# Rescheduling the record scatters of the last groups on the GpSimd queue

A Trainium2 kernel in raw Bass, reviewed for correctness before it was run.

## The reference

~~~python
import numpy as np
import jax
import jax.numpy as jnp
def _softmax(x, axis=-1):
    return jax.nn.softmax(x, axis=axis)
def _gelu(x):
    return jax.nn.gelu(x, approximate=True)
def _silu(x):
    return jax.nn.silu(x)
def _sigmoid(x):
    return jax.nn.sigmoid(x)
def _layernorm(x, axis=-1, eps=1e-05):
    m = jnp.mean(x, axis=axis, keepdims=True)
    v = jnp.var(x, axis=axis, keepdims=True)
    return (x - m) / jnp.sqrt(v + eps)
def _scatter_add(tgt, idx, src, axis=0):
    return tgt.at[idx].add(src)
def _segment_sum(src, seg, n):
    return jax.ops.segment_sum(src, seg, n)
kernel_name = 'mk_flamingo_gated_d1_seqx_r8_84c938'
def setup_inputs(seed: int=0):
    np.random.seed(seed)
    _w = jnp.asarray
    def _rec_inputs():
        import jax
        import jax.numpy as jnp
        _rk = jax.random.key(seed)
        x = -0.0002928 + 1 * jax.random.normal(jax.random.fold_in(_rk, 1), (32, 128, 128), jnp.float32)
        _lenS = 128 - jax.random.randint(jax.random.fold_in(_rk, 7), (32,), 0, max(1, 128 // 4) + 1, jnp.int32)
        _lenS2 = 128 - jax.random.randint(jax.random.fold_in(_rk, 8), (32,), 0, max(1, 128 // 4) + 1, jnp.int32)
        _ctx_1024P = jax.random.normal(jax.random.fold_in(_rk, 11), (32, 16, 128), jnp.float32)
        _ctx_1024c = jax.random.dirichlet(jax.random.fold_in(_rk, 511), 0.3 * jnp.ones((16,), jnp.float32), (32, 128))
        _ctx_1024t = jnp.einsum('bsk,bkd->bsd', _ctx_1024c, _ctx_1024P)
        _ctx_1024t = _ctx_1024t * jax.lax.rsqrt(jnp.mean(jnp.square(_ctx_1024t)) + 1e-12) * 0.953939
        ctx_1024 = -1.39393e-06 + 0.999914 * (_ctx_1024t + 0.3 * jax.random.normal(jax.random.fold_in(_rk, 611), (32, 128, 128), jnp.float32))
        _g = jax.random.normal(jax.random.fold_in(_rk, 9001), (2, 1), jnp.float32)
        _g = jnp.sign(_g) * jnp.maximum(jnp.abs(_g), 1.0) + (_g == 0) * 1.0
        g_xattn = _g[0]
        g_ffn = _g[1]
        return (x, ctx_1024, g_xattn, g_ffn)
    x, ctx_1024, g_xattn, g_ffn = _rec_inputs()
    def _L0_xattn_setup():
        import jax, jax.numpy as jnp
        import numpy as np
        DIM = 128
        HEADS = 16
        HEAD_DIM = DIM // HEADS
        SCALE = HEAD_DIM ** (-0.5)
        B, N, S = (2, 256, 256)
        def _slice_head(x, W_qkv, b_qkv, idx):
            b, l, _ = x.shape
            qkv = (x @ W_qkv + b_qkv).reshape(b, l, 3, HEADS, HEAD_DIM)
            return jnp.transpose(qkv[:, :, idx], (0, 2, 1, 3))
        key = jax.random.key(seed)
        ks = jax.random.split(key, 5)
        return {'query': jax.random.normal(ks[0], (B, N, DIM), dtype=jnp.float32), 'key': jax.random.normal(ks[1], (B, S, DIM), dtype=jnp.float32), 'value': jax.random.normal(ks[2], (B, S, DIM), dtype=jnp.float32), 'W_qkv': jax.random.normal(ks[3], (DIM, 3 * DIM), dtype=jnp.float32) * DIM ** (-0.5), 'b_qkv': jnp.zeros((3 * DIM,), dtype=jnp.float32), 'W_out': jax.random.normal(ks[4], (DIM, DIM), dtype=jnp.float32) * DIM ** (-0.5), 'b_out': jnp.zeros((DIM,), dtype=jnp.float32)}
    _L0_xattn_all = _L0_xattn_setup()
    _L0_xattn_in = {k: v for k, v in _L0_xattn_all.items() if k in ('W_qkv', 'b_qkv', 'W_out', 'b_out')}
    del _L0_xattn_all
    def _L0_ffn_setup():
        import jax, jax.numpy as jnp
        import numpy as np
        def _moe_forward(x, Wg, W1, b1, W2, b2):
            B, S, H = x.shape
            E = Wg.shape[1]
            tokens = x.reshape(-1, H)
            T = tokens.shape[0]
            C = -(-T // E)
            logits = tokens @ Wg
            gates = jax.nn.softmax(logits, axis=-1)
            idx = jnp.argmax(gates, axis=1)
            mask1 = jax.nn.one_hot(idx, E, dtype=gates.dtype)
            locations1 = jnp.cumsum(mask1, axis=0) - 1.0
            mask1 = mask1 * (locations1 < C).astype(gates.dtype)
            loc_s = jnp.sum(locations1 * mask1, axis=1).astype(jnp.int32)
            gates1 = jnp.sum(gates * mask1, axis=1)
            loc_oh = jax.nn.one_hot(loc_s, C, dtype=gates.dtype)
            dispatch = mask1[:, :, None] * loc_oh[:, None, :]
            combine = gates1[:, None, None] * dispatch
            expert_in = jnp.einsum('tec,th->ech', dispatch, tokens)
            hidden = jax.nn.relu(jnp.einsum('ech,ehf->ecf', expert_in, W1) + b1[:, None, :])
            expert_out = jnp.einsum('ecf,efh->ech', hidden, W2) + b2[:, None, :]
            out = jnp.einsum('tec,ech->th', combine, expert_out)
            return out.reshape(B, S, H)
        key = jax.random.key(seed)
        ks = jax.random.split(key, 6)
        B, S, H, F, E = (4, 256, 128, 512, 8)
        x = jax.random.normal(ks[0], (B, S, H), dtype=jnp.float32)
        Wg = jax.random.normal(ks[1], (H, E), dtype=jnp.float32) * (1.0 / np.sqrt(H))
        W1 = jax.random.normal(ks[2], (E, H, F), dtype=jnp.float32) * (1.0 / np.sqrt(H))
        b1 = jnp.zeros((E, F), dtype=jnp.float32)
        W2 = jax.random.normal(ks[3], (E, F, H), dtype=jnp.float32) * (1.0 / np.sqrt(F))
        b2 = jnp.zeros((E, H), dtype=jnp.float32)
        return {'x': x, 'Wg': Wg, 'W1': W1, 'b1': b1, 'W2': W2, 'b2': b2}
    _L0_ffn_all = _L0_ffn_setup()
    _L0_ffn_in = {k: v for k, v in _L0_ffn_all.items() if k in ('Wg', 'W1', 'b1', 'W2', 'b2')}
    del _L0_ffn_all
    return {'x': x, 'ctx_1024': ctx_1024, 'g_xattn': g_xattn, 'g_ffn': g_ffn, 'L0_xattn_W_qkv': _L0_xattn_in['W_qkv'], 'L0_xattn_b_qkv': _L0_xattn_in['b_qkv'], 'L0_xattn_W_out': _L0_xattn_in['W_out'], 'L0_xattn_b_out': _L0_xattn_in['b_out'], 'L0_ffn_Wg': _L0_ffn_in['Wg'], 'L0_ffn_W1': _L0_ffn_in['W1'], 'L0_ffn_b1': _L0_ffn_in['b1'], 'L0_ffn_W2': _L0_ffn_in['W2'], 'L0_ffn_b2': _L0_ffn_in['b2']}
def reference(x, ctx_1024, g_xattn, g_ffn, L0_xattn_W_qkv, L0_xattn_b_qkv, L0_xattn_W_out, L0_xattn_b_out, L0_ffn_Wg, L0_ffn_W1, L0_ffn_b1, L0_ffn_W2, L0_ffn_b2):
    import jax
    import jax.numpy as jnp
    def _L0_xattn_ref(query, key, value, W_qkv, b_qkv, W_out, b_out):
        import jax, jax.numpy as jnp
        import numpy as np
        DIM = 128
        HEADS = 16
        HEAD_DIM = DIM // HEADS
        SCALE = HEAD_DIM ** (-0.5)
        B, N, S = (2, 256, 256)
        def _slice_head(x, W_qkv, b_qkv, idx):
            b, l, _ = x.shape
            qkv = (x @ W_qkv + b_qkv).reshape(b, l, 3, HEADS, HEAD_DIM)
            return jnp.transpose(qkv[:, :, idx], (0, 2, 1, 3))
        q = _slice_head(query, W_qkv, b_qkv, 0)
        k = _slice_head(key, W_qkv, b_qkv, 1)
        v = _slice_head(value, W_qkv, b_qkv, 2)
        attn = jnp.einsum('bhnd,bhsd->bhns', q, k) * SCALE
        attn = jax.nn.softmax(attn, axis=-1)
        out = jnp.einsum('bhns,bhsd->bhnd', attn, v)
        out = jnp.transpose(out, (0, 2, 1, 3)).reshape(query.shape[0], query.shape[1], DIM)
        return out @ W_out + b_out
    def _L0_ffn_ref(x, Wg, W1, b1, W2, b2):
        import jax, jax.numpy as jnp
        import numpy as np
        def _moe_forward(x, Wg, W1, b1, W2, b2):
            B, S, H = x.shape
            E = Wg.shape[1]
            tokens = x.reshape(-1, H)
            T = tokens.shape[0]
            C = -(-T // E)
            logits = tokens @ Wg
            gates = jax.nn.softmax(logits, axis=-1)
            idx = jnp.argmax(gates, axis=1)
            mask1 = jax.nn.one_hot(idx, E, dtype=gates.dtype)
            locations1 = jnp.cumsum(mask1, axis=0) - 1.0
            mask1 = mask1 * (locations1 < C).astype(gates.dtype)
            loc_s = jnp.sum(locations1 * mask1, axis=1).astype(jnp.int32)
            gates1 = jnp.sum(gates * mask1, axis=1)
            loc_oh = jax.nn.one_hot(loc_s, C, dtype=gates.dtype)
            dispatch = mask1[:, :, None] * loc_oh[:, None, :]
            combine = gates1[:, None, None] * dispatch
            expert_in = jnp.einsum('tec,th->ech', dispatch, tokens)
            hidden = jax.nn.relu(jnp.einsum('ech,ehf->ecf', expert_in, W1) + b1[:, None, :])
            expert_out = jnp.einsum('ecf,efh->ech', hidden, W2) + b2[:, None, :]
            out = jnp.einsum('tec,ech->th', combine, expert_out)
            return out.reshape(B, S, H)
        return _moe_forward(x, Wg, W1, b1, W2, b2)
    x = x + jnp.tanh(g_xattn[0]) * _L0_xattn_ref(_layernorm(x, axis=-1), ctx_1024, ctx_1024, L0_xattn_W_qkv, L0_xattn_b_qkv, L0_xattn_W_out, L0_xattn_b_out)
    x = x + jnp.tanh(g_ffn[0]) * _L0_ffn_ref(_layernorm(x, axis=-1), L0_ffn_Wg, L0_ffn_W1, L0_ffn_b1, L0_ffn_W2, L0_ffn_b2)
    return x
_drawn_inputs = setup_inputs
def setup_inputs(seed=0):
    import zlib
    import numpy as np
    out = dict(_drawn_inputs(seed))
    spreads = {'L0_xattn_b_qkv': (0.0, 0.1),
     'L0_xattn_b_out': (0.0, 0.1),
     'L0_ffn_b1': (0.0, 0.36),
     'L0_ffn_b2': (0.0, 0.1)}
    factors = {}
    for name, (base, spread) in spreads.items():
        noise = np.random.default_rng([zlib.crc32(name.encode()), seed]).standard_normal(out[name].shape)
        drawn = base * np.exp(spread * noise) if base else spread * noise
        out[name] = jnp.asarray(drawn.astype(out[name].dtype))
    for name, factor in factors.items():
        out[name] = (out[name] * factor).astype(out[name].dtype)
    return out
~~~

## The kernel before

This version passed the check below.

Parts that the change does not touch are left out, as marked.

~~~python
import struct
from contextlib import ExitStack
import concourse.bass as bass
from concourse import mybir
F32 = mybir.dt.float32
BF16 = mybir.dt.bfloat16
U32 = mybir.dt.uint32
ALU = mybir.AluOpType
ACT = mybir.ActivationFunctionType
AX = mybir.AxisListType
P = 128
GB = 4
EPS = 1e-5
Q_PARTS = (0, 0, 0, 1, 1, 2)
K_PARTS = (0, 1, 2, 0, 1, 0)
REC = 2 * P + 2
ONES_B = struct.unpack("<f", struct.pack("<I", 0x3F803F80))[0]
def flamingo_kernel(nc, x, ctx_in, g_xattn, g_ffn, w_qkv, b_qkv, w_out, b_out, wg, w1, b1, w2, b2, consts, out):
    B, L, D = x.shape
    E, _, F = w1.shape
    T = B * L
    CAP = -(-T // E)
    DE = D + E
    HEADS = 16
    HD = D // HEADS
    HV = 32
    SCALE = float(HD) ** -0.5
    NG = B // GB
    GT = GB * L
    SLOTS = len(Q_PARTS)
    HALF = P // 2
    HH = HEADS // 2
    KR = HALF - 2
    FC = F // P
    ET = CAP // P
    NONE = 2 * T
    FIRST, LAST = -8, 4 * (NG - 1) + 11
    assert L == P and D == P and CAP == 4 * P and F == 4 * P and E == 8
    with ExitStack() as ctx:
        def sb(name, shape, dt=F32):
            return ctx.enter_context(nc.sbuf_tensor(name, shape, dt))
        def ps(name, banks=2):
            return ctx.enter_context(nc.psum_tensor(name, [P, banks, 512], F32))
        def sem(name):
            return ctx.enter_context(nc.semaphore(name))
        def sem2(name):
            return [sem(name + "0"), sem(name + "1")]
        rec_dram = nc.dram_tensor("rec_dram", (T, REC), F32).ap()
        S = ps("S")
        TS = ps("TS")
        O = ps("O", 1)
        M = ps("M", 1)
        X = ps("X")
# ... lines 54 to 136 left out
        s_zero, s_vset, s_tanh, s_pset, s_gain = sem("s_zero"), sem("s_vset"), sem("s_tanh"), sem("s_pset"), sem("s_gain")
        x_in = [sem(f"x_in{i}") for i in range(NG)]
        c_in, m_in = sem2("c_in"), sem2("m_in")
        q_in, k_in = [sem(f"q_in{i}") for i in range(3)], [sem(f"k_in{i}") for i in range(3)]
# ... lines 141 to 153 left out
        a_xn = sem("a_xn")
        v_rl, v_on, v_x1, v_st2, v_mv2, g_xn2 = sem("v_rl"), sem("v_on"), sem("v_x1"), sem("v_st2"), sem("v_mv2"), sem("g_xn2")
        v_lraw, v_ldif, v_route, v_mask, v_pos, v_place, v_slot = (sem("v_lraw"), sem("v_ldif"), sem("v_route"), sem("v_mask"),
                                                                sem("v_pos"), sem("v_place"), sem("v_slot"))
# ... lines 158 to 170 left out
        rec_v = rec_dram.rearrange("(e t p) c -> e p t c", t=ET, p=P)
        def is_batch(n):
            return 0 <= n < B
        def is_group(g):
            return 0 <= g < NG
        BATCH_TASKS = ("m", "at", "back", "oT")
        def x_tasks(c):
# ... lines 178 to 185 left out
            bank2 = [("m", c - 1), ("back", c - 4), ("oT", c - 4)]
            ok = lambda t: t is not None and (is_batch(t[1]) if t[0] in BATCH_TASKS else is_group(t[1]))
            return [[t for t in bank if ok(t)] for bank in (bank0, bank1, bank2)]
        before = {}
# ... lines 190 to 195 left out
        emptied = {"v": v_v, "cT": a_cT, "k": a_kf, "xl": v_xl, "pos": v_pos, "xT": a_xT, "q": a_qf,
                   "m": v_m, "at": v_x1, "back": v_on, "oT": a_oT}
        m_out = M[0:HEADS, 0, 0:P]
        back_out = M[:, 0, 0:2 * L]
# ... lines 200 to 216 left out
        ZEROED = 8
# ... lines 218 to 224 left out
        def _(sp):
# ... lines 226 to 249 left out
            def pack(H, lo, hi):
# ... lines 251 to 259 left out
                for i in range(lo, hi):
                    side, s = pieces[i]
                    part = (K_PARTS if side == "k" else Q_PARTS)[s]
                    if i % SLOTS == 0:
                        sp.wait_ge(a_k if side == "k" else a_q, H + 1)
                    elif part == 1:
                        sp.wait_ge(k_rest if side == "k" else q_rest, H + 1)
                    elif part == 2:
                        sp.wait_ge(k_split if side == "k" else q_split, H + 1)
                    dst = (kp if side == "k" else qp)[H % 3][s:P:HD, :, :]
                    src = parts[side == "k"][H % 2][:, part, :]
                    sp.dma_start(dst, src).then_inc((k_in if side == "k" else q_in)[H % 3], 16)
            def step(c):
                j, g = c % GB, c // GB
                loads, stores = j == 0 and is_group(g + 2), j == 0 and is_group(g - 2)
                if is_batch(c - 1):
                    n, p = c - 1, (c - 1) % 2
                    G = n // GB
                    t0 = (n % GB) * L
                    for i in range(2):
                        sp.wait_ge((a_m, v_m)[i], c)
                        sp.dma_start(qp[G % 3][KR + i:P:HALF, :, t0:t0 + L], mrow[p][:, i, :]).then_inc(m_in[p], 16)
                if is_group(g + 1):
                    if g + 1 == 0:
                        if j == 2:
                            pack(0, 0, 2 * SLOTS)
                    elif j < 3:
                        pack(g + 1, 4 * j, 4 * j + 4)
                if stores:
                    sp.wait_ge(v_x1, GB * (g - 2) + GB)
                    sl = bass.ds((g - 2) * GB, GB)
                    sp.dma_start(out_v[:, sl, :], rec[(g - 2) % 3][:, :, D:2 * D]).then_inc(x1_out[(g - 2) % 3], 16)
# ... lines 292 to 295 left out
                if c == -8:
                    late_loads()
                if j == 1 and 2 <= g + 3 < NG:
                    rows = slice((g + 3) * GB, (g + 4) * GB)
                    sp.dma_start(x_sb[:, rows, 0:D], x_v[:, rows, :]).then_inc(x_in[g + 3], 16)
# ... lines 301 to 312 left out
            for p in range(3):
                sp.wait_ge(sent[p], zeros_sent(p) + 16 * GB * len(range(p, NG, 3)))
            for e in range(2):
                load_xe(e)
# ... lines 317 to 330 left out
            for p in range(3):
                sp.wait_ge(x1_out[p], 16 * len(range(p, NG, 3)))
            for p in range(2):
                sp.wait_ge(fin_out[p], 16 * ET * (E // 2))
        @block.tensor
        def _(pe):
            def group_task(name, idx):
                bank_free(pe, name, idx)
                if name == "cT":
# ... lines 340 to 344 left out
                    mm.then_inc(p_cT, 1)
                elif name == "xT":
                    pe.wait_ge(a_xn, idx + 1)
                    for k in range(GB):
                        mm = nc.tensor.transpose(X[:, 0, k * L:(k + 1) * L], xn[:, k, :], ident)
                    mm.then_inc(p_xT, 1)
                elif name == "k":
                    pe.wait_ge(a_cT, idx + 1)
                    if idx == 0:
                        pe.wait_ge(s_vset, 1)
                    nc.tensor.matmul(X[:, 1, :], wk_dh[:], cT[idx % 2][:], start=True, stop=True).then_inc(p_k, 1)
                elif name == "q":
                    pe.wait_ge(a_xT, idx + 1)
                    nc.tensor.matmul(X[:, 0, :], wq_dh[:], xnT[idx % 2][:], start=True, stop=True).then_inc(p_q, 1)
                elif name == "v":
                    for k in range(GB):
                        mm = nc.tensor.matmul(X[:, 1, k * L:(k + 1) * L], cT[idx % 2][:, k * L:(k + 1) * L],
                                              wqkv[:, 2 * D:3 * D], start=True, stop=True)
                    mm.then_inc(p_v, 1)
                elif name == "xl":
                    if idx == 0:
                        pe.wait_ge(v_wgc, 1)
# ... lines 367 to 369 left out
                    mm.then_inc(p_xl, 1)
                elif name == "pos":
                    pe.wait_ge(v_mask, idx + 1)
                    nc.tensor.matmul(X[:, 1, 0:GB * E], before_b[:], mask[:].rearrange("p k e -> p (k e)"), start=True, stop=False)
# ... lines 374 to 422 left out
            def step(c):
# ... lines 424 to 426 left out
                at_q = {0: [t for t in groups if t[0] in ("v", "cT") or t[0] == "k" and j == 3], 1: [],
                        2: [t for t in groups if t[0] in ("xT", "q", "xl") or t[0] == "k" and j == 2],
                        3: [t for t in groups if t[0] == "pos"]}
                if is_batch(c):
                    scores(c, 0)
                if is_batch(c - 2):
                    shifted(c - 2, 0)
                if is_batch(c - 1):
                    bank_free(pe, "m", c - 1)
                    pe.wait_ge(v_red, 4 * c)
                    nc.tensor.transpose(m_out, negm[(c - 1) % 2][:], ident).then_inc(p_m, 1)
                for t in at_q[0]:
                    group_task(t[0], t[1])
                if is_batch(c - 5):
                    bank_free(pe, "at", c - 5)
                    pe.wait_ge(a_oT, c - 4)
                    nc.tensor.matmul(X[:, 0, 0:DE], onT[(c - 5) % 2][:], wout_g[:], start=True, stop=True).then_inc(p_at, 1)
                if is_batch(c - 3):
                    values(c - 3, 0, 0)
                if is_batch(c - 4):
                    bank_free(pe, "back", c - 4)
                    pe.wait_ge(a_O, c - 3)
                    for u in range(2):
                        mm = nc.tensor.transpose(back_out[:, u * L:(u + 1) * L], oraw[(c - 4) % 2][:, u * L:(u + 1) * L], ident)
                    mm.then_inc(p_back, 1)
                if is_batch(c - 3):
                    values(c - 3, 0, 1)
                if is_batch(c):
                    scores(c, 1)
                if is_batch(c - 2):
                    shifted(c - 2, 1)
                for t in at_q[2]:
                    group_task(t[0], t[1])
                if is_batch(c - 3):
                    values(c - 3, 1, 0)
                for t in at_q[3]:
                    group_task(t[0], t[1])
                if is_batch(c - 4):
                    bank_free(pe, "oT", c - 4)
                    pe.wait_ge(v_on, c - 3)
                    nc.tensor.transpose(oT_out, on[(c - 4) % 2][:], ident).then_inc(p_oT, 1)
                if is_batch(c - 3):
                    values(c - 3, 1, 1)
                if c == -6:
# ... lines 471 to 523 left out
        def _(act):
# ... lines 525 to 551 left out
            def step(c):
                j, g = c % GB, c // GB
                if is_batch(c - 4):
                    n = c - 4
                    act.wait_ge(p_O, n + 1)
                    if n >= 2:
                        act.wait_ge(p_back, n - 1)
                    nc.scalar.activation(oraw[n % 2][:], o_out, ACT.Copy).then_inc(a_O, 1)
                if is_batch(c - 2):
                    exps(c - 2, 0, 0)
                if is_batch(c - 1):
                    n = c - 1
                    act.wait_ge(p_m, n + 1)
                    if n >= 2:
                        act.wait_ge(m_in[n % 2], 32 * (n // 2))
                    nc.scalar.activation(mrow[n % 2][:, 0, :], m_out, ACT.Copy).then_inc(a_m, 1)
                if is_batch(c - 2):
                    exps(c - 2, 0, 1)
                if j == (2 if g + 2 else 1) and is_group(g + 2):
                    H = g + 2
# ... lines 572 to 575 left out
                if c == -6:
                    act.wait_ge(s_bias, 64)
                if j == (3 if g + 2 else 2) and is_group(g + 2):
                    proj(1, g + 2)
                    if g + 2 == 0:
                        first_part(1, 0)
                if j == 2 and is_group(g + 2) and g + 2 != 0:
                    normed1(g + 2, (2, 3)).then_inc(a_xn, 1)
                if c == -5:
                    act.wait_ge(s_vset, 2)
                if c == -4:
                    act.wait_ge(s_gain, 32)
                    nc.scalar.activation(tg[:], gains[:], ACT.Tanh).then_inc(s_tanh, 1)
                if j == 1 and is_group(g + 2) and g + 2 >= 2:
                    normed1(g + 2, (0, 1))
                if is_batch(c - 2):
                    exps(c - 2, 1, 0)
                    exps(c - 2, 1, 1)
                if j == 2 and is_group(g + 2):
                    H = g + 2
# ... lines 596 to 598 left out
                    nc.scalar.activation(xnT[H % 2][:], X[:, 0, :], ACT.Copy).then_inc(a_xT, 1)
                if j == 3 and is_group(g + 2):
                    proj(0, g + 2)
                if j == 3 and is_group(g + 2) and g + 2 != 0:
                    first_part(1, g + 2)
                if j == 3 and is_group(g + 2):
                    first_part(0, g + 2)
                if is_batch(c - 4):
                    n = c - 4
                    act.wait_ge(p_oT, n + 1)
# ... lines 609 to 611 left out
                if j == 1 and g + 2 == 0:
                    normed1(0, (0, 1, 2, 3)).then_inc(a_xn, 1)
                elif c == -3:
                    normed1(1, (0, 1))
                if j == 1 and is_group(g - 2):
                    G = g - 2
# ... lines 618 to 641 left out
        def _(dve):
            V = nc.vector
# ... lines 644 to 670 left out
            def residual(n):
# ... lines 672 to 674 left out
                if n % GB == 0 and G >= 3:
                    dve.wait_ge(sent[G % 3], zeros_sent(G % 3) + 16 * GB * (G // 3))
                    dve.wait_ge(x1_out[G % 3], 16 * (G // 3))
                V.tensor_tensor(row1, X[:, 0, 0:DE], x_sb[:, n, :], ALU.add).then_inc(v_x1, 1)
                dve.wait_ge(v_x1, n + 1)
                V.bn_stats(st2[:, n % GB, :], row1[:, 0:D]).then_inc(v_st2, 1)
            def moments2(G):
# ... lines 682 to 723 left out
            ROUTE = 4
            def route(G):
                def done(i):
                    dve.wait_ge(v_route, ROUTE * G + i)
                lgs = rec[G % 3][:, :, 2 * D:2 * D + E]
                dve.wait_ge(v_x1, GB * G + GB)
                if G >= 1:
                    dve.wait_ge(v_slot, G)
# ... lines 732 to 743 left out
            def scaled(G):
                dve.wait_ge(v_lraw, G + 1)
                dve.wait_ge(g_rs2, G + 1)
                V.tensor_tensor(ldif[:], ldif[:], rs2[:, 1, :].unsqueeze(2).broadcast_to([P, GB, E]), ALU.mult).then_inc(v_ldif, 1)
            PLACE = 2
            def positions(G):
                dve.wait_ge(p_pos, G + 1)
                V.tensor_tensor(at_e[:].rearrange("p k e -> p (k e)"), X[:, 1, 0:GB * E],
                                mask[:].rearrange("p k e -> p (k e)"), ALU.mult).then_inc(v_pos, 1)
            def place(G):
                def done(i):
                    dve.wait_ge(v_place, PLACE * G + i)
                dve.wait_ge(v_pos, G + 1)
                dve.wait_ge(a_lexp, G + 1)
                V.tensor_reduce(loc[:], at_e[:], AX.X, ALU.add)
                V.tensor_reduce(lsum[:], lexp[:], AX.X, ALU.add).then_inc(v_place, 1)
                V.tensor_copy(rec[G % 3][:, :, 2 * D + 1], token_code[:, bass.ds(G * GB, GB)])
                done(1)
                V.tensor_scalar(over[:], loc[:], float(CAP), float(NONE), ALU.is_ge, ALU.mult)
                V.scalar_tensor_tensor(base[:], choice[:], float(CAP), loc[:], ALU.mult, ALU.add).then_inc(v_place, 1)
                V.reciprocal(rec[G % 3][:, :, 2 * D], lsum[:])
                done(2)
                V.tensor_tensor(slot[G % 3][:], base[:], over[:], ALU.add).then_inc(v_slot, 1)
            def ones_in(i):
                V.memset(kp[i][:].rearrange("p h n -> p (h n)").bitcast(F32), ONES_B).then_inc(v_pad, 1)
            def weights():
                dve.wait_ge(s_wqkv, 16)
                V.tensor_copy(wk_dh[:].rearrange("p (a d h) -> p a d h", a=2, d=HD),
                              wqkv[:, D:2 * D].rearrange("p (a h d) -> p a d h", a=2, d=HD))
                V.tensor_copy(wq_dh[:].rearrange("p (a d h) -> p a d h", a=2, d=HD),
                              wqkv[:, 0:D].rearrange("p (a h d) -> p a d h", a=2, d=HD)).then_inc(s_vset, 1)
            def step(c):
                j, g = c % GB, c // GB
                if j == 2 and is_group(g - 2):
                    positions(g - 2)
                if is_batch(c):
                    top(c, 0)
                if is_batch(c - 1):
                    lower_part(c - 1)
                if j == 1 and is_group(g):
                    value_rows(g)
                if is_batch(c - 5):
                    residual(c - 5)
                if is_batch(c - 4):
                    normalise(c - 4)
                if j == 0 and is_group(g - 2):
                    moments2(g - 2)
                if c == -7:
                    gathered1(0)
                if c == -7:
                    weights()
                if j == 1 and is_group(g + 2) and g + 2 >= 2:
                    offset1(g + 2)
                if is_batch(c):
                    top(c, 1)
                if j == 0 and is_group(g):
                    x_logits(g)
                if j == 0 and is_group(g - 2):
                    route(g - 2)
                if j == 1 and is_group(g - 2):
                    scaled(g - 2)
                if j == 2 and is_group(g - 2):
                    place(g - 2)
                if c == -6:
                    split(dve, V, 1, 0)
                    moments1(1)
                if c == -5:
                    gathered1(1)
                    split(dve, V, 0, 0)
                    offset1(1)
                if c == -8:
                    moments1(0)
                if j == 3 and is_group(g + 3) and g + 3 >= 2:
                    moments1(g + 3)
                    gathered1(g + 3)
                if c == -7:
                    offset1(0)
                if c == -7:
                    dve.wait_ge(s_bias, 64)
                    V.tensor_scalar(bq_s[:], bqk[:, 0:1], SCALE, None, ALU.mult).then_inc(s_vset, 1)
                    ones_in(1)
            ones_in(0)
            dve.wait_ge(s_cst, 16)
            for c in range(FIRST, LAST + 1):
                if c == -4:
                    ones_in(2)
                    V.tensor_copy(before_b[:], cst[:, P:2 * P])
                    V.memset(ones_b[:], 1.0)
                    V.memset(mask[:], 0.0)
                    V.memset(seen[:], 0.0)
                    dve.wait_ge(p_wm, 1)
                    dve.wait_ge(s_wg, 16)
                    V.tensor_tensor(wg_c[:], wg_sb[:], O[:, 0, 0:E], ALU.subtract).then_inc(v_wgc, 1)
                    dve.wait_ge(s_late, 48)
                    dve.wait_ge(s_tanh, 1)
                    V.tensor_scalar(wout_g[:, 0:D], wout[:], tg[:, 0:1], None, ALU.mult)
                    V.tensor_scalar(bout_g[:, 0:D], bout[:], tg[:, 0:1], None, ALU.mult).then_inc(s_vset, 1)
                step(c)
                if c == 0:
                    dve.wait_ge(p_wT, 1)
                    V.tensor_copy(outT[:].rearrange("p i n -> p (i n)"), O[:, 0, 0:2 * P]).then_inc(v_wT, 1)
                if c == 1:
                    dve.wait_ge(p_wl, 1)
                    V.tensor_copy(wout_g[:, D:DE], O[:, 0, 0:E])
                    V.tensor_copy(bout_g[:, D:DE], O[:, 0, E:2 * E]).then_inc(v_wl, 1)
            def relus(e):
                p = e % 2
                for f in (1, 3):
                    dve.wait_ge(p_H, 4 * e + f + 1)
                    if e >= 2 and f == 1:
                        dve.wait_ge(p_Y, e - 1)
                    if f == 1 and e < E - 1:
                        if e >= 1:
                            dve.wait_ge(v_H, 2 * e)
                        load_b1(e + 1)
                    V.tensor_scalar(hid[p][:, f, :], (O if f == 1 else M)[:, 0, :], b1_dve[p][:, 0, f:f + 1], 0.0, ALU.add, ALU.max).then_inc(v_H, 1)
            def load_b1(e):
                return V.tensor_copy(b1_dve[e % 2][:], b1_all[:, bass.ds(e, 1), :])
            def finish(e):
                p = e % 2
                dve.wait_ge(xr_in[p], 16 * (e // 2) + 16)
                if e >= 2:
                    dve.wait_ge(fin_out[p], 64 * (e // 2))
                V.tensor_scalar(gate2[p][:], xr[p][:, :, D], tg[:, 1:2], None, ALU.mult).then_inc(v_gate2, 1)
                V.tensor_scalar(tok[p][:], xr[p][:, :, D + 1], -1.0, float(NONE), ALU.mult, ALU.add).then_inc(v_tok, 1)
                dve.wait_ge(p_Y, e + 1)
                if e >= 1:
                    dve.wait_ge(v_fin, e)
                V.tensor_tensor(yb[:].rearrange("p (t n) -> p t n", n=D), X[:, p, :].rearrange("p (t n) -> p t n", n=D),
                                b2_all[:, bass.ds(e, 1), :].broadcast_to([P, ET, D]), ALU.add).then_inc(v_yb, 1)
                dve.wait_ge(v_yb, e + 1)
                for t in range(ET):
                    mm = V.scalar_tensor_tensor(fin[p][:, t, :], yb[:, t * D:(t + 1) * D], gate2[p][:, t:t + 1],
                                                xr[p][:, t, 0:D], ALU.mult, ALU.add)
                mm.then_inc(v_fin, 1)
            dve.wait_ge(b12_in, 32)
            load_b1(0).then_inc(v_b1, 1)
            dve.wait_ge(v_b1, 1)
            relus(0)
            for e in range(1, E):
                relus(e)
                finish(e - 1)
            finish(E - 1)
        @block.gpsimd
        def _(pool):
            G_ = nc.gpsimd
            def fence():
                return G_.tensor_tensor(fence_p[:], pool_c[:, 0, 0:1], pool_c[:, 0, 0:1], ALU.add).then_inc(g_fence, 1)
            def root(H, mv, rs, ready, e):
                pool.wait_ge(ready, H + 1)
                G_.tensor_tensor(rs[:, 0, :], mv[:, :, 1], pool_c[:, 0, :], ALU.add).then_inc(e, 1)
                pool.wait_ge(e, H + 1)
                return G_.tensor_tensor(rs[:, 1, :], rs[:, 0, :], pool_c[:, 1, :], ALU.pow)
            def norm2(G):
                to, spread = rec[G % 3][:, :, 0:D], [P, GB, D]
                if G >= 1:
                    pool.wait_ge(v_ldif, G)
                root(G, mv2, rs2, v_mv2, g_e2).then_inc(g_rs2, 1)
                G_.tensor_tensor(to, rec[G % 3][:, :, D:2 * D], mv2[:, :, 0:1].broadcast_to(spread), ALU.subtract).then_inc(g_sub2, 1)
                pool.wait_ge(g_rs2, G + 1)
                pool.wait_ge(g_sub2, G + 1)
                G_.tensor_tensor(to, to, rs2[:, 1, :].unsqueeze(2).broadcast_to(spread), ALU.mult).then_inc(g_xn2, 1)
            def scatter(G, k):
                p = G % 3
                if k == 0:
                    if G == 0:
                        for q in range(3):
                            pool.wait_ge(sent[q], zeros_sent(q))
                    pool.wait_ge(g_xn2, G + 1)
                    pool.wait_ge(v_slot, G + 1)
                    if G == NG - 1:
                        pool.wait_ge(g_fence, NG - 1)
                    fence()
                G_.indirect_dma_start(rec_dram, bass.IndirectOffsetOnAxis(slot[p][:, k:k + 1], 0), rec[p][:, k, 0:REC], None,
                                      bounds_check=T - 1, oob_is_err=False).then_inc(sent[p], 16)
            def step(c):
                j, g = c % GB, c // GB
                if j == 0 and is_group(g + 2) and g + 2 >= 2:
                    root(g + 2, mv1, rs1, v_mv1, g_e1).then_inc(g_rs1, 1)
                if j == 0 and is_group(g - 2):
                    norm2(g - 2)
                if c in (-7, -3):
                    root(g + 2, mv1, rs1, v_mv1, g_e1).then_inc(g_rs1, 1)
                if c == -7:
                    for i in (1, 2):
                        G_.memset(qp[i][:].rearrange("p h n -> p (h n)").bitcast(F32), 0.0).then_inc(g_pad, 1)
                for i in ((c - 1,) if 0 <= c - 1 < ZEROED else ()):
                    zero_records(i)
                if j == 1 and is_group(g + 1) and g + 1 != 0:
                    split(pool, G_, 0, g + 1)
                if j == 2 and is_group(g):
                    H = g
                    pool.wait_ge(a_xn, H + 1)
                    pool.wait_ge(v_xl, H + 1)
                    if H == 0:
                        pool.wait_ge(v_wl, 1)
                    rows = x_sb[:, H * GB:(H + 1) * GB, :]
                    G_.tensor_tensor(rows, rows, bout_g[:].unsqueeze(1).broadcast_to([P, GB, DE]), ALU.add).then_inc(g_xb, 1)
                if j == 3 and is_group(g + 2) and g + 2 != 0:
                    split(pool, G_, 1, g + 2)
                if j == 3 and g - 2 == NG - 1:
                    for k in range(GB):
                        scatter(NG - 1, k)
                elif j == 3 and is_group(g - 2):
                    scatter(g - 2, 0)
                elif j < 3 and is_group(g - 3):
                    if is_batch(c - 5):
                        pool.wait_ge(v_x1, c - 4)
                    scatter(g - 3, j + 1)
            def zero_records(i):
                pool.dma_start(rec_dram[i * (T // ZEROED):(i + 1) * (T // ZEROED), :].rearrange("(p a) c -> p a c", p=P),
                               zeros[:].unsqueeze(1).broadcast_to([P, T // P // ZEROED, REC])).then_inc(sent[i % 3], 16)
            G_.memset(mean_w[:], 1.0 / D).then_inc(g_mean, 1)
            G_.memset(pool_c[:, 0, :], EPS)
            G_.memset(pool_c[:, 1, :], -0.5).then_inc(s_pset, 1)
            G_.memset(zeros[:], 0.0).then_inc(s_zero, 1)
            pool.wait_ge(s_zero, 1)
            for i in range(2):
                G_.memset(vals[i][:], 0.0).then_inc(g_zero, 1)
            pool.wait_ge(g_zero, 2)
            for i in range(2):
                for a in range(2):
                    one = a * (HV // 2) + HD
                    G_.memset(vals[i][:, :, a * HH:(a + 1) * HH, one:one + 1], 1.0).then_inc(g_vals, 1)
            pool.wait_ge(s_pset, 1)
            run_steps(step)
            def rows_out(e):
                p = e % 2
                pool.wait_ge(v_fin, e + 1)
                pool.wait_ge(v_tok, e + 1)
                pool.wait_ge(g_fence, NG + e)
                fence()
                for t in range(ET):
                    G_.indirect_dma_start(out_rows, bass.IndirectOffsetOnAxis(tok[p][:, t:t + 1], 0), fin[p][:, t, :], None,
                                          bounds_check=T - 1, oob_is_err=False).then_inc(fin_out[p], 16)
            for p in range(3):
                pool.wait_ge(x1_out[p], 16 * len(range(p, NG, 3)))
            for e in range(E):
                rows_out(e)
_INS = ['x', 'ctx_1024', 'g_xattn', 'g_ffn', 'L0_xattn_W_qkv', 'L0_xattn_b_qkv', 'L0_xattn_W_out', 'L0_xattn_b_out',
        'L0_ffn_Wg', 'L0_ffn_W1', 'L0_ffn_b1', 'L0_ffn_W2', 'L0_ffn_b2']
def kernel(**inputs):
    import numpy as _np
    import concourse.bacc as _bacc
    from concourse import mybir as _mybir
    from concourse.bass_utils import run_bass_kernel_spmd as _run
    nc = _bacc.Bacc("TRN2", target_bir_lowering=False, num_devices=1)
    arrays, args = {}, []
    for name in _INS:
        a = _np.ascontiguousarray(inputs[name])
        arrays[f"in_{name}_dram"] = a
        args.append(nc.dram_tensor(f"in_{name}_dram", a.shape, _mybir.dt.from_np(a.dtype), kind="ExternalInput").ap())
    n_b, n_e, n_k = inputs['x'].shape[0], inputs['L0_ffn_Wg'].shape[1], GB
    tokens = _np.arange(n_b * P, dtype=_np.float32).reshape(n_b, P).T
    consts = _np.concatenate([_np.eye(P), _np.triu(_np.ones((P, P)), 1),
                              _np.tile(_np.arange(n_e), (P, n_k)), 2 * n_b * P - tokens], axis=1).astype(_np.float32)
    arrays["in_consts_dram"] = consts
    args.append(nc.dram_tensor("in_consts_dram", consts.shape, _mybir.dt.float32, kind="ExternalInput").ap())
    shape = tuple(inputs['x'].shape)
    args.append(nc.dram_tensor("out_0_dram", shape, _mybir.dt.float32, kind="ExternalOutput").ap())
    flamingo_kernel(nc, *args)
    r = _run(nc, [arrays], core_ids=[0])
    return r.results[0]["out_0_dram"]
~~~

## The change

The change moves the routed-record scatters of the second-to-last group earlier, so that fewer indirect DMAs remain in the tail before the expert phase. That group's four scatters are issued two at a time in steps 34 and 35, as soon as its slots exist. They are no longer spread over steps 35 to 38, the last three of them behind the last group's normalisation. Earlier groups keep one scatter per step with the same pacing on `v_x1`, and the last group still goes out at once in step 39.

~~~diff
--- before.py
+++ after.py
@@ -940,17 +940,19 @@
                     rows = x_sb[:, H * GB:(H + 1) * GB, :]
                     G_.tensor_tensor(rows, rows, bout_g[:].unsqueeze(1).broadcast_to([P, GB, DE]), ALU.add).then_inc(g_xb, 1)
                 if j == 3 and is_group(g + 2) and g + 2 != 0:
                     split(pool, G_, 1, g + 2)
-                if j == 3 and g - 2 == NG - 1:
+                if j < 3 and is_group(g - 3) and g - 3 < NG - 2:
+                    pool.wait_ge(v_x1, min(c - 4, B))
+                    scatter(g - 3, j + 1)
+                if j >= 2 and g - 2 == NG - 2:
+                    for k in range(GB // 2):
+                        scatter(NG - 2, (j - 2) * (GB // 2) + k)
+                elif j == 3 and g - 2 == NG - 1:
                     for k in range(GB):
                         scatter(NG - 1, k)
                 elif j == 3 and is_group(g - 2):
                     scatter(g - 2, 0)
-                elif j < 3 and is_group(g - 3):
-                    if is_batch(c - 5):
-                        pool.wait_ge(v_x1, c - 4)
-                    scatter(g - 3, j + 1)
             def zero_records(i):
                 pool.dma_start(rec_dram[i * (T // ZEROED):(i + 1) * (T // ZEROED), :].rearrange("(p a) c -> p a c", p=P),
                                zeros[:].unsqueeze(1).broadcast_to([P, T // P // ZEROED, REC])).then_inc(sent[i % 3], 16)
             G_.memset(mean_w[:], 1.0 / D).then_inc(g_mean, 1)
~~~

## The check

The check is the build for the chip, then a run in the instruction-level simulator with its race detector on. The run must end, and the outputs must be finite and agree with the reference within bounds. The ways it can end:

A. it passes
B. a data race: two accesses to the same memory (SBUF, PSUM or DRAM) that nothing orders, a PSUM bank conflict among them
C. a semaphore race: a wait that different increments can meet, or an increment or clear that is not ordered with a wait and can change what the wait sees
D. deadlock or hang: instructions wait on each other for ever, whether the build finds the cycle, the simulator stops, or the run times out
E. NaN or inf turns up in an output or on the way
F. wrong values: finite, but they differ from the reference by more than the check allows
G. a read of memory that was never written or still holds another tile's data, or an access out of bounds
H. the build refuses the kernel: no space, an operand or instruction that the hardware rules do not allow, or a check of the builder such as low-precision accumulation
I. the chip stops the program with an error

## The review, before the run

The sizes are B = 32, GB = 4, NG = 8, with steps c from -8 to 39. Only the Pool queue's order changes.

**Which scatters run.**
- For groups 0 to 5, `scatter(G, 0)` is still issued at c = 4G+11. `scatter(G, j+1)` is still issued at c = 4G+12+j through `is_group(g - 3) and g - 3 < NG - 2`.
- Group 6 has `g - 2 == NG - 2` at g = 8. At c = 34, `(j - 2) * 2 + k` gives k = 0 and 1; at c = 35 it gives 2 and 3.
- At c = 35 the first branch hides `elif j == 3 and is_group(g - 2)`, so k = 0 is not sent twice. At c = 36 to 38, g - 3 = 6 fails `< 6`, so nothing repeats.
- Group 7 goes out at c = 39. Every (G, k) runs exactly once.

**Real queue difference.** Pool had no other work between `scatter(5, 3)` at c = 34 and the old `scatter(6, 0)` at c = 35.
- The old order was (5,3), (6,0), `norm2(7)`, wait `v_x1 >= 32`, (6,1), (6,2), (6,3), group 7.
- The new order is (5,3), (6,0) to (6,3), `norm2(7)`, group 7. Three DMAs move ahead of `norm2(7)` and one wait disappears.

**Pacing wait.** For the remaining uses c is at most 34, so `min(c - 4, B)` equals c - 4, at most 30. The old `is_batch(c - 5)` was always true there, so the values are the same.

**Data read by (6,1) to (6,3): the least trusted place.** They read `rec[0][:, k, 0:REC]` and `slot[0]`, and have no waits of their own.
- `scatter(6, 0)` precedes them on the same queue with `pool.wait_ge(g_xn2, G + 1)` and `pool.wait_ge(v_slot, G + 1)`, both 7.
- `g_xn2` covers columns 0:D for all four k. `v_slot` follows the residual rows, the token code, the reciprocal gate and the slots in `place(6)`.
- Group 7 already sends four scatters behind these two waits. The dropped `v_x1 >= 32` concerned batches 28 to 31, which live in `rec[1]`.

**`norm2(7)` without that wait.** It already ran before the old `v_x1` wait within step 36. It is ordered by `v_mv2 >= 8` and `v_ldif >= 7`. It writes `rec[1]`, while the in-flight group 6 DMAs read `rec[0]`. Residual 28 waited for `sent[1]` and `x1_out[1]` before `rec[1]` was reused.

**Deadlock.** Pool blocks on `v_slot >= 7`, produced by DVE at c = 34. In `scaled(6)` DVE needs `g_rs2 >= 7`, which `norm2(6)` gave at c = 32. Group 7's `g_xb` was issued at c = 30. Residual 28 needs the scatters of groups 1 and 4, the last of them issued at c = 30. Nothing DVE, PE or ACT needs up to `place(6)` sits behind the moved DMAs. The old queue blocked on the same value, with the same work before it.

**Semaphores.** `sent[0]` still collects 12 scatters of 16 plus the zero fills, so SP's final total is unchanged. DVE's wait on `sent[0]` for group 6 is at c = 29. It precedes `v_slot = 7`, so group 6's own increments cannot satisfy it. The Trainium skill's "DMA: Bandwidth & Descriptors" page warns about in-flight DMAs sharing a semaphore; here the final wait is for the full sum.

**Fence.** It still runs once per group at k = 0. `g_xn2 >= G + 1` comes from a Pool instruction issued after the previous fence. Group 7 also waits `g_fence >= 7`, which still holds, and `rows_out` counts from NG as before.

**DRAM destinations.** Slots are distinct, and overflow rows land at 2T or above and are dropped by `bounds_check`. Closer issue therefore creates no overlapping row. The zero fills were already awaited at group 0. Five scatters close together is in line with the old tail, where three were followed by four.

**Reuse.** `rec[0]` and `slot[0]` have no group 9, so no later group writes them. Shapes, dtypes, PSUM and numerics are untouched.

Chances: A 94, B 2, C 1, D 1, E 0, F 1, G 0, H 1, I 0.

Forecast: A

## The result

The version passed the check. It also gave the right result on a Trainium2 chip.

## An earlier try

An earlier version of this change deadlocked:

~~~text
DeadlockException: Deadlock detected!
simulate(): machine quiescent with 24 timeline(s) still parked — deadlock:
  core 0 I-3180: parked on DeviceAcquire { device: Engine { engine: PE, component: WAIT_STAGE }, role: OTHER, parts: DeviceParts { mask: 65535, mode: 0 } }
  core 0 I-3180: parked on SemWait { wait: SyncWait { sync_type: semaphore, id: 208, ant_name: Some("xe_in0"), wait_mode: sem_ge_imm, wait_value: Some(16), wait_reg: None }, receive_overhead_ns: 29 }
  core 0 I-3181: parked on DeviceAcquire { device: Engine { engine: PE, component: WAIT_STAGE }, role: OTHER, parts: DeviceParts { mask: 65535, mode: 0 } }
  core 0 I-3182: parked on DeviceAcquire { device: Engine { engine: PE, component: WAIT_STAGE }, role: OTHER, parts: DeviceParts { mask: 65535, mode: 0 } }
  core 0 I-3183: parked on DeviceAcquire { device: Engine { engine: PE, component: WAIT_STAGE }, role: OTHER, parts: DeviceParts { mask: 65535, mode: 0 } }
  core 0 I-3185: parked on DeviceAcquire { device: Engine { engine: PE, component: WAIT_STAGE }, role: OTHER, parts: DeviceParts { mask: 65535, mode: 0 } }
[cut]
~~~

From that version to this one:

~~~diff
--- before.py
+++ after.py
@@ -935,29 +935,29 @@
                     H = g
                     pool.wait_ge(a_xn, H + 1)
                     pool.wait_ge(v_xl, H + 1)
                     if H == 0:
                         pool.wait_ge(v_wl, 1)
                     rows = x_sb[:, H * GB:(H + 1) * GB, :]
                     G_.tensor_tensor(rows, rows, bout_g[:].unsqueeze(1).broadcast_to([P, GB, DE]), ALU.add).then_inc(g_xb, 1)
                 if j == 3 and is_group(g + 2) and g + 2 != 0:
                     split(pool, G_, 1, g + 2)
-                if j == 3 and g - 2 == NG - 1:
+                if j < 3 and is_group(g - 3) and g - 3 < NG - 2:
+                    pool.wait_ge(v_x1, min(c - 4, B))
+                    scatter(g - 3, j + 1)
+                if j >= 2 and g - 2 == NG - 2:
+                    for k in range(GB // 2):
+                        scatter(NG - 2, (j - 2) * (GB // 2) + k)
+                elif j == 3 and g - 2 == NG - 1:
                     for k in range(GB):
                         scatter(NG - 1, k)
-                elif j >= 2 and g - 2 == NG - 2:
-                    for k in range(GB // 2):
-                        scatter(NG - 2, (j - 2) * (GB // 2) + k)
                 elif j == 3 and is_group(g - 2):
                     scatter(g - 2, 0)
-                elif j < 3 and is_group(g - 3) and g - 3 < NG - 2:
-                    pool.wait_ge(v_x1, c - 4)
-                    scatter(g - 3, j + 1)
             def zero_records(i):
                 pool.dma_start(rec_dram[i * (T // ZEROED):(i + 1) * (T // ZEROED), :].rearrange("(p a) c -> p a c", p=P),
                                zeros[:].unsqueeze(1).broadcast_to([P, T // P // ZEROED, REC])).then_inc(sent[i % 3], 16)
             G_.memset(mean_w[:], 1.0 / D).then_inc(g_mean, 1)
             G_.memset(pool_c[:, 0, :], EPS)
             G_.memset(pool_c[:, 1, :], -0.5).then_inc(s_pset, 1)
             G_.memset(zeros[:], 0.0).then_inc(s_zero, 1)
             pool.wait_ge(s_zero, 1)
             for i in range(2):
~~~

## Which parts matter

Each of these was run through the same check:

- the change without its part at lines 944 to 944 (from `if j == 3 and g - 2 == NG - 1:`) of the kernel before: deadlocked ("DeadlockException: Deadlock detected! / simulate(): machine quiescent with 5 timeline(s) still parked — deadlock: /   core 0 I-1860: parked on SemWait { wait: SyncWait { sync_type: semaphore, id: 180, ant_name: Some("v_on"), wait_mode: sem_ge_imm, wait_value: Some(14), wait_reg: None }, receive_overhead_ns: 12 }")
- the change without its part at lines 949 to 952 (from `elif j < 3 and is_group(g - 3):`) of the kernel before: failed with a data race ("RaceCondition: Single-core race (core 0) / WRITE(rec_dram) without proper synchronization with prior op WRITE(rec_dram) that updates sent0 to 80, but this WRITE only waited on sent0 >= 48. Both are SDMA packets (numbered per (queue, engine) ring, over the whole run, in the order their producers registered them): prior is packet #9 on SWDGE queue 0 (qPoolDynamic) engine 0; current is packet #10 on SWDGE queue 0 (qPoolDynamic) engine 0: same ring (engine 0), but no packet from #9 up to (not including) #10 carries DMB or WB, and a bit on the later packet it")

## Why

With B = 32 and GB = 4 there are NG = 8 groups, and steps run from -8 to 39. The change redistributes scatters over trips, so it needs every pair (G, k) to be issued exactly once, and only after its data.

**Step 34 is the critical trip.** There j = 2 and g = 8, so two conditions are true at once. `if j < 3 and is_group(g - 3) and g - 3 < NG - 2:` asks for (5,3), because g - 3 = 5. `if j >= 2 and g - 2 == NG - 2:` asks for (6,0) and (6,1), because g - 2 = 6. In this version they are two separate `if` statements, so both run.

In the earlier try both stood in one `elif` chain, with the group 6 branch first. By count, (5,3) was the only scatter lost: step 35 still gave (6,2) and (6,3), and groups 0 to 4 never meet the group 6 branch. Group 5 counts on `sent[2]`. Its zero fills are i = 2 and 5, worth 32, and groups 2 and 5 owe eight scatters of 16, so the full value is 160. Seven scatters reach 144.

SP, after its steps, stands at `sp.wait_ge(sent[p], zeros_sent(p) + 16 * GB * len(range(p, NG, 3)))`, which comes before `load_xe(e)`. Pool has already passed step 34 and has no further increment for `sent[2]`. SP therefore never loads the expert input. The report shows a wait on `xe_in0` for 16, with PE's wait stage held. The SP entry is not in the printed part of the report, so that link is counted from the code.

**The new first branch must carry k = 1 to 3 of groups 0 to 5.** With the part at line 944 left out, nothing issues k = 1 to 3 of groups 0 to 6. `sent[0]` then stops at 48 + 16 = 64. `residual(12)`, in DVE's step 17, needs 48 + 64 = 112. In the same DVE step `normalise(13)` comes after it, and PE's step 17 holds `pe.wait_ge(v_on, c - 3)` with value 14. The report names exactly `v_on` at 14. PE waits for DVE, and DVE waits for scatters that Pool never issues.

**The old branch must go.** With lines 949 to 952 kept, step 12 issues (0,1) twice. `sent0` runs 48, then 64 after (0,0), then 80 after the first (0,1). The race report names a prior write that takes `sent0` to 80, and a current write that waited only for 48, which is the zero-fill wait. Both write the same rows of `rec_dram`, and the shared queue does not order them.

**The data of (6,1) to (6,3).** They have no waits of their own. (6,0) goes first on the same queue with `pool.wait_ge(g_xn2, G + 1)` and `pool.wait_ge(v_slot, G + 1)`, both 7, and these cover all four k of `rec[0]` and `slot[0]`. Issuing a k above 0 ahead of (6,0) would lose that cover (not run).

**The dropped wait.** The old `v_x1 >= 32` at step 36 concerned batches 28 to 31 in `rec[1]`. `norm2(7)` stood before it in the same step and has its own wait on `v_mv2`.

**`min(c - 4, B)`.** For groups up to 5, c is at most 34, so the value is at most 30 and the `min` never acts. It is not what cured the deadlock. This version without it was not run.

The evidence does not settle whether the earlier scatters save time. No timing is shown.

## On a chip

The simulator checked one set of inputs under its own timing, and the separate chip run shown also gave the right result. Neither shows every DMA timing: the Trainium skill's page "DMA: Bandwidth & Descriptors" says that two DMAs on one queue are not ordered in their writes, so the closer scatters rely on distinct slots within `rec_dram` and on SP's wait for the full `sent[p]` sum, both of which rest on the code.

## The review in hindsight

The forecast was right. The deciding step was the enumeration: `scatter(G, j+1)` "is still issued at c = 4G+12+j", with the new order written as "(5,3), (6,0) to (6,3), `norm2(7)`, group 7", and the sentence "Every (G, k) runs exactly once." That closes both the lost scatter of the earlier try and the double scatter of the left-out run.

One real weakness is where it put its doubt. It called the data read by (6,1) to (6,3) the least trusted place, although two waits on the same queue cover them plainly. The fragile point was step 34, where two conditions hold together and only the break between the first `if` and the next one lets both (5,3) and the pair (6,0), (6,1) be issued. The review's list relies on that without saying it. It discussed the `elif` only for step 35, where the hiding of k = 0 is wanted.

Its semaphore paragraph said SP's final total for `sent[0]` is unchanged. The sum that the earlier try's slip at step 34 spoiled is `sent[2]`, which needs 160 and which it did not count separately.

The remaining checks, on the pacing value of at most 30, on DVE's `sent[0]` wait at step 29 and on the reuse of `rec[0]`, agree with the code.

## What to carry to other kernels

When work is moved between trips of a software pipeline, list every (item, trip) pair and look for trips in which two branch conditions hold at once: an `elif` there silently drops one. Count each completion semaphore to its final value. In the runs above, one dropped DMA surfaced as a deadlock on other engines in the following phase, and one DMA issued twice surfaced as a write race on the same DRAM rows.
